# Rescheduling the batch round: next batch's token normalisation moved ahead of the key–value stage, and two value-convolution taps moved into the previous round

A Trainium2 kernel in raw Bass, reviewed for correctness before it was run.

## The reference

~~~python
import numpy as np
import jax
import jax.numpy as jnp
def _softmax(x, axis=-1):
    return jax.nn.softmax(x, axis=axis)
def _gelu(x):
    return jax.nn.gelu(x, approximate=True)
def _silu(x):
    return jax.nn.silu(x)
def _sigmoid(x):
    return jax.nn.sigmoid(x)
def _layernorm(x, axis=-1, eps=1e-05):
    m = jnp.mean(x, axis=axis, keepdims=True)
    v = jnp.var(x, axis=axis, keepdims=True)
    return (x - m) / jnp.sqrt(v + eps)
def _scatter_add(tgt, idx, src, axis=0):
    return tgt.at[idx].add(src)
def _segment_sum(src, seg, n):
    return jax.ops.segment_sum(src, seg, n)
kernel_name = 'mk_metaformer_d1_conv_nchw384_r4_c982e1'
def setup_inputs(seed: int=0):
    np.random.seed(seed)
    _w = jnp.asarray
    def _rec_inputs():
        import jax
        import jax.numpy as jnp
        _gk = jax.random.key(seed)
        x = -9.309e-05 + 1 * jax.random.normal(jax.random.fold_in(_gk, 1), (4, 96, 56, 56), jnp.float32)
        return x
    x = _rec_inputs()
    def _L0_conv_setup():
        import jax, jax.numpy as jnp
        import numpy as np
        from jax import lax
        B, C, H, W = (4, 96, 56, 56)
        NH, HC, STRIDE = (12, 32, 2)
        SCALE = HC ** (-0.5)
        def _dwconv(x, w, b, stride):
            y = lax.conv_general_dilated(x, w, (stride, stride), [(1, 1), (1, 1)], dimension_numbers=('NCHW', 'OIHW', 'NCHW'), feature_group_count=x.shape[1])
            return y + b[None, :, None, None]
        def _grid_sample_bilinear(value, grid):
            Hh, Ww = (value.shape[2], value.shape[3])
            ix = (grid[..., 0] + 1.0) * 0.5 * (Ww - 1)
            iy = (grid[..., 1] + 1.0) * 0.5 * (Hh - 1)
            x0 = jnp.floor(ix)
            y0 = jnp.floor(iy)
            wx = ix - x0
            wy = iy - y0
            x0i = jnp.clip(x0, 0, Ww - 1).astype(jnp.int32)
            x1i = jnp.clip(x0 + 1, 0, Ww - 1).astype(jnp.int32)
            y0i = jnp.clip(y0, 0, Hh - 1).astype(jnp.int32)
            y1i = jnp.clip(y0 + 1, 0, Hh - 1).astype(jnp.int32)
            def per_b(img, y0i, y1i, x0i, x1i, wx, wy):
                v00 = img[:, y0i, x0i]
                v01 = img[:, y0i, x1i]
                v10 = img[:, y1i, x0i]
                v11 = img[:, y1i, x1i]
                return v00 * (1 - wx) * (1 - wy) + v01 * wx * (1 - wy) + v10 * (1 - wx) * wy + v11 * wx * wy
            return jax.vmap(per_b)(value, y0i, y1i, x0i, x1i, wx, wy)
        def _ref_points(Hk, Wk):
            ref_y = jnp.linspace(0.5, Hk - 0.5, Hk)
            ref_x = jnp.linspace(0.5, Wk - 0.5, Wk)
            ry, rx = jnp.meshgrid(ref_y, ref_x, indexing='ij')
            return jnp.stack([ry / Hk * 2 - 1, rx / Wk * 2 - 1], axis=-1)
        key = jax.random.key(seed)
        ks = jax.random.split(key, 10)
        s = 0.05
        return {'x': jax.random.normal(ks[0], (B, C, H, W), jnp.float32), 'w_v': jax.random.normal(ks[1], (C, 1, 3, 3), jnp.float32) * s, 'b_v': jnp.zeros((C,), jnp.float32), 'w_q': jax.random.normal(ks[2], (C, 1, 3, 3), jnp.float32) * s, 'b_q': jnp.zeros((C,), jnp.float32), 'w_k': jax.random.normal(ks[3], (C, 1, 3, 3), jnp.float32) * s, 'b_k': jnp.zeros((C,), jnp.float32), 'w_off1': jax.random.normal(ks[4], (C, 1, 3, 3), jnp.float32) * s, 'b_off1': jnp.zeros((C,), jnp.float32), 'ln_g': jnp.ones((C,), jnp.float32), 'ln_b': jnp.zeros((C,), jnp.float32), 'w_off2': jax.random.normal(ks[5], (2, C), jnp.float32) * s, 'w_out': jax.random.normal(ks[6], (C, C), jnp.float32) * s}
    _L0_conv_all = _L0_conv_setup()
    _L0_conv_in = {k: v for k, v in _L0_conv_all.items() if k in ('w_v', 'b_v', 'w_q', 'b_q', 'w_k', 'b_k', 'w_off1', 'b_off1', 'ln_g', 'ln_b', 'w_off2', 'w_out')}
    del _L0_conv_all
    def _L0_ffn_setup():
        import jax, jax.numpy as jnp
        import numpy as np
        NUM_EXPERTS = 4
        TOP_K = 2
        DIM = 96
        HID = 4 * DIM
        key = jax.random.key(seed)
        ks = jax.random.split(key, 5)
        B, S = (16, 512)
        scale_in = 1.0 / np.sqrt(DIM)
        scale_hid = 1.0 / np.sqrt(HID)
        return {'x': jax.random.normal(ks[0], (B, S, DIM), dtype=jnp.float32), 'gate_w': jax.random.normal(ks[1], (DIM, NUM_EXPERTS), dtype=jnp.float32) * scale_in, 'gate_b': jnp.zeros((NUM_EXPERTS,), dtype=jnp.float32), 'w1': jax.random.normal(ks[2], (NUM_EXPERTS, DIM, HID), dtype=jnp.float32) * scale_in, 'b1': jnp.zeros((NUM_EXPERTS, HID), dtype=jnp.float32), 'w2': jax.random.normal(ks[3], (NUM_EXPERTS, HID, DIM), dtype=jnp.float32) * scale_hid, 'b2': jnp.zeros((NUM_EXPERTS, DIM), dtype=jnp.float32)}
    _L0_ffn_all = _L0_ffn_setup()
    _L0_ffn_in = {k: v for k, v in _L0_ffn_all.items() if k in ('gate_w', 'gate_b', 'w1', 'b1', 'w2', 'b2')}
    del _L0_ffn_all
    return {'x': x, 'L0_conv_w_v': _L0_conv_in['w_v'], 'L0_conv_b_v': _L0_conv_in['b_v'], 'L0_conv_w_q': _L0_conv_in['w_q'], 'L0_conv_b_q': _L0_conv_in['b_q'], 'L0_conv_w_k': _L0_conv_in['w_k'], 'L0_conv_b_k': _L0_conv_in['b_k'], 'L0_conv_w_off1': _L0_conv_in['w_off1'], 'L0_conv_b_off1': _L0_conv_in['b_off1'], 'L0_conv_ln_g': _L0_conv_in['ln_g'], 'L0_conv_ln_b': _L0_conv_in['ln_b'], 'L0_conv_w_off2': _L0_conv_in['w_off2'], 'L0_conv_w_out': _L0_conv_in['w_out'], 'L0_ffn_gate_w': _L0_ffn_in['gate_w'], 'L0_ffn_gate_b': _L0_ffn_in['gate_b'], 'L0_ffn_w1': _L0_ffn_in['w1'], 'L0_ffn_b1': _L0_ffn_in['b1'], 'L0_ffn_w2': _L0_ffn_in['w2'], 'L0_ffn_b2': _L0_ffn_in['b2']}
def reference(x, L0_conv_w_v, L0_conv_b_v, L0_conv_w_q, L0_conv_b_q, L0_conv_w_k, L0_conv_b_k, L0_conv_w_off1, L0_conv_b_off1, L0_conv_ln_g, L0_conv_ln_b, L0_conv_w_off2, L0_conv_w_out, L0_ffn_gate_w, L0_ffn_gate_b, L0_ffn_w1, L0_ffn_b1, L0_ffn_w2, L0_ffn_b2):
    import jax
    import jax.numpy as jnp
    def _L0_conv_ref(x, w_v, b_v, w_q, b_q, w_k, b_k, w_off1, b_off1, ln_g, ln_b, w_off2, w_out):
        import jax, jax.numpy as jnp
        import numpy as np
        from jax import lax
        B, C, H, W = (4, 96, 56, 56)
        NH, HC, STRIDE = (12, 32, 2)
        SCALE = HC ** (-0.5)
        def _dwconv(x, w, b, stride):
            y = lax.conv_general_dilated(x, w, (stride, stride), [(1, 1), (1, 1)], dimension_numbers=('NCHW', 'OIHW', 'NCHW'), feature_group_count=x.shape[1])
            return y + b[None, :, None, None]
        def _grid_sample_bilinear(value, grid):
            Hh, Ww = (value.shape[2], value.shape[3])
            ix = (grid[..., 0] + 1.0) * 0.5 * (Ww - 1)
            iy = (grid[..., 1] + 1.0) * 0.5 * (Hh - 1)
            x0 = jnp.floor(ix)
            y0 = jnp.floor(iy)
            wx = ix - x0
            wy = iy - y0
            x0i = jnp.clip(x0, 0, Ww - 1).astype(jnp.int32)
            x1i = jnp.clip(x0 + 1, 0, Ww - 1).astype(jnp.int32)
            y0i = jnp.clip(y0, 0, Hh - 1).astype(jnp.int32)
            y1i = jnp.clip(y0 + 1, 0, Hh - 1).astype(jnp.int32)
            def per_b(img, y0i, y1i, x0i, x1i, wx, wy):
                v00 = img[:, y0i, x0i]
                v01 = img[:, y0i, x1i]
                v10 = img[:, y1i, x0i]
                v11 = img[:, y1i, x1i]
                return v00 * (1 - wx) * (1 - wy) + v01 * wx * (1 - wy) + v10 * (1 - wx) * wy + v11 * wx * wy
            return jax.vmap(per_b)(value, y0i, y1i, x0i, x1i, wx, wy)
        def _ref_points(Hk, Wk):
            ref_y = jnp.linspace(0.5, Hk - 0.5, Hk)
            ref_x = jnp.linspace(0.5, Wk - 0.5, Wk)
            ry, rx = jnp.meshgrid(ref_y, ref_x, indexing='ij')
            return jnp.stack([ry / Hk * 2 - 1, rx / Wk * 2 - 1], axis=-1)
        Bx, Cx, Hx, Wx = x.shape
        value = _dwconv(x, w_v, b_v, 1)
        query = _dwconv(x, w_q, b_q, 1).reshape(Bx * NH, HC, -1)
        key = _dwconv(x, w_k, b_k, STRIDE).reshape(Bx * NH, HC, -1)
        off = _dwconv(x, w_off1, b_off1, STRIDE)
        o = jnp.transpose(off, (0, 2, 3, 1))
        mu = o.mean(-1, keepdims=True)
        var = o.var(-1, keepdims=True)
        o = (o - mu) / jnp.sqrt(var + 1e-05) * ln_g + ln_b
        o = jax.nn.gelu(o, approximate=False)
        offset = jnp.einsum('bhwc,pc->bhwp', o, w_off2)
        Hk, Wk = (offset.shape[1], offset.shape[2])
        ref = _ref_points(Hk, Wk)[None]
        pos = jnp.tanh(offset + ref)
        grid = pos[..., ::-1]
        v_sampled = _grid_sample_bilinear(value, grid)
        v_sampled = v_sampled.reshape(Bx * NH, HC, -1)
        attn = jnp.einsum('bcm,bcn->bmn', query, key) * SCALE
        out = jnp.einsum('bmn,bcn->bcm', attn, v_sampled)
        out = out.reshape(Bx, Cx, Hx, Wx)
        y = jnp.einsum('bchw,oc->bohw', out, w_out)
        return y
    def _L0_ffn_ref(x, gate_w, gate_b, w1, b1, w2, b2):
        import jax, jax.numpy as jnp
        import numpy as np
        NUM_EXPERTS = 4
        TOP_K = 2
        DIM = 96
        HID = 4 * DIM
        scores = jnp.einsum('bsd,de->bse', x, gate_w) + gate_b
        probs = jax.nn.softmax(scores, axis=-1)
        topk_vals, topk_idx = jax.lax.top_k(probs, TOP_K)
        mask = jnp.sum(jax.nn.one_hot(topk_idx, NUM_EXPERTS, dtype=probs.dtype), axis=-2)
        masked = probs * mask
        masked = masked / (jnp.sum(masked, axis=-1, keepdims=True) + 1e-09)
        h = jax.nn.gelu(jnp.einsum('bsd,edh->ebsh', x, w1) + b1[:, None, None, :], approximate=False)
        y = jnp.einsum('ebsh,ehd->ebsd', h, w2) + b2[:, None, None, :]
        out = jnp.einsum('bse,ebsd->bsd', masked, y)
        return out
    def _gn(v, G=32, eps=1e-05):
        B_, C_, H_, W_ = v.shape
        g = v.reshape(B_, G, C_ // G, H_, W_)
        m = jnp.mean(g, axis=(2, 3, 4), keepdims=True)
        s = jnp.var(g, axis=(2, 3, 4), keepdims=True)
        return ((g - m) / jnp.sqrt(s + eps)).reshape(v.shape)
    def _ln_c(v, eps=1e-06):
        m = jnp.mean(v, axis=1, keepdims=True)
        s = jnp.var(v, axis=1, keepdims=True)
        return (v - m) / jnp.sqrt(s + eps)
    def _ln_t(v, eps=1e-05):
        m = jnp.mean(v, axis=-1, keepdims=True)
        s = jnp.var(v, axis=-1, keepdims=True)
        return (v - m) / jnp.sqrt(s + eps)
    def _to_tokens(v):
        B_, C_, H_, W_ = v.shape
        return v.reshape(B_, C_, H_ * W_).transpose(0, 2, 1)
    def _from_tokens(t, like):
        B_, C_, H_, W_ = like.shape
        return t.transpose(0, 2, 1).reshape(B_, C_, H_, W_)
    x = x + _L0_conv_ref(_ln_c(x), L0_conv_w_v, L0_conv_b_v, L0_conv_w_q, L0_conv_b_q, L0_conv_w_k, L0_conv_b_k, L0_conv_w_off1, L0_conv_b_off1, L0_conv_ln_g, L0_conv_ln_b, L0_conv_w_off2, L0_conv_w_out)
    t = _to_tokens(x)
    t = t + _L0_ffn_ref(_ln_t(t), L0_ffn_gate_w, L0_ffn_gate_b, L0_ffn_w1, L0_ffn_b1, L0_ffn_w2, L0_ffn_b2)
    x = _from_tokens(t, x)
    return x
_drawn_inputs = setup_inputs
def setup_inputs(seed=0):
    import zlib
    import numpy as np
    out = dict(_drawn_inputs(seed))
    spreads = {'L0_conv_b_v': (0.0, 0.1),
     'L0_conv_b_q': (0.0, 0.1),
     'L0_conv_b_k': (0.0, 0.1),
     'L0_conv_b_off1': (0.0, 0.1),
     'L0_conv_ln_g': (1.0, 0.2),
     'L0_conv_ln_b': (0.0, 0.1),
     'L0_ffn_gate_b': (0.0, 0.1),
     'L0_ffn_b1': (0.0, 0.1),
     'L0_ffn_b2': (0.0, 0.1)}
    factors = {}
    for name, (base, spread) in spreads.items():
        noise = np.random.default_rng([zlib.crc32(name.encode()), seed]).standard_normal(out[name].shape)
        drawn = base * np.exp(spread * noise) if base else spread * noise
        out[name] = jnp.asarray(drawn.astype(out[name].dtype))
    for name, factor in factors.items():
        out[name] = (out[name] * factor).astype(out[name].dtype)
    return out
~~~

## The kernel before

This version passed the check below.

Parts that the change does not touch are left out, as marked.

~~~python
import concourse.bass as bass
from concourse import mybir
from contextlib import ExitStack
BATCH, C, H, W = 4, 96, 56, 56
PIX = H * W
HK, WK = H // 2, W // 2
SAMPLES = HK * WK
HEADS, HC = 12, 32
CH_PER_HEAD = C // HEADS
QUARTERS = HC // CH_PER_HEAD
QPIX = PIX // QUARTERS
SCALE = HC ** -0.5
EXPERTS, HID = 4, 4 * C
LN1_EPS, OFF_EPS, LN2_EPS = 1e-6, 1e-5, 1e-5
TP = 112
NT = PIX // TP
GRP = 4
NG = NT // GRP
GPIX = GRP * TP
SP = 98
NS = SAMPLES // SP
YPIX = QPIX // 2
NY = PIX // YPIX
HCH = 128
NCH = EXPERTS * HID // HCH
CPE = HID // HCH
TAPS = 9
PAIRS = PIX // 2
ODD_BASE = PAIRS + 1
TABLE_ROWS = ODD_BASE + PAIRS
def jobs(name, number):
    return [(name, g) for g in range(number)]
ACT_HEAD = jobs("xT", NG) + jobs("xc", NG) + jobs("offT", 2) + jobs("keyT", 2) + jobs("offc", 2)
ACT_REST = (jobs("valT", NG) + jobs("xT", NG) + jobs("mix", QUARTERS) + jobs("xc", NG) + jobs("offT", 2)
            + jobs("x1T", NG) + jobs("keyT", 2) + jobs("offc", 2) + jobs("x1c", NG) + jobs("gateT", 1))
DVE_HEAD = jobs("offs", 1)
DVE_REST = jobs("kv", QUARTERS) + jobs("y", NY) + jobs("offs", 1) + jobs("score", 1)
HEAD_STEPS, REST_STEPS = 73, 154
CHUNKS = NG * NCH
OUTPUTS = NG * EXPERTS
FREE_OUTPUTS = EXPERTS
NORM_DVE = 4
GATHER_AFTER = 2
QUERY_AHEAD = 3
GATES_US = 8
ROUND = [("valT", 31, 5), ("xT", 14, 5), ("kv", 20, 7.8), ("xc", 14, 5), ("y", 6, 23), ("offT", 23, 1.5),
         ("x1T", 0, 5), ("keyT", 0, 1.5), ("offc", 7, 1.5), ("offs", 3, 1.3), ("x1c", 8, 5), ("tanh", 4, 0),
         ("score", 9, 7), ("exp", 8, 0), ("gateT", 8, 0.5)]
LAST_ROUND = [("valT", 31, 5), ("kv", 34, 7.8), ("y", 8, 23), ("x1T", 22, 5), ("x1c", 12, 5),
              ("score", 9, 7), ("exp", 2, 0), ("gateT", 6, 0.5)]
CHUNK_US, OUTPUT_US = 1.31, 0.62
NOT_BY_DVE = ("offs", "xT")
class Plan:
    def __init__(self, stages):
        self.at, self.dve_us = {}, {}
        dve_us = pe_us = since = 0.0
        chunk = CHUNK_US - OUTPUT_US / CPE
        stretch = (CHUNKS * chunk + sum(pe for _, _, pe in stages)) / sum(dve for _, dve, _ in stages)
        for name, dve, pe in stages:
            dve_us += dve * stretch
            since += dve
            room = (dve_us - pe_us) / chunk
            self.at[name] = min(CHUNKS, max([0, round(room)] + list(self.at.values())))
            pe_us += pe
            if name not in NOT_BY_DVE:
                self.dve_us[name] = since
                since = 0.0
    def outputs(self, name):
        return max(0, (self.at[name] - 1) // CPE - 1)
PLAN, LAST_PLAN = Plan(ROUND), Plan(LAST_ROUND)
for plan in (PLAN, LAST_PLAN):
    assert EXPERTS * (GATHER_AFTER + 1) <= plan.outputs("kv")
    assert plan.outputs("valT") < EXPERTS * (GATHER_AFTER + 2)
def build(nc, t, out):
    f32, f32r, i32 = mybir.dt.float32, mybir.dt.float32r, mybir.dt.int32
    ALU, ACT, AX = mybir.AluOpType, mybir.ActivationFunctionType, mybir.AxisListType
    table = nc.dram_tensor("value_table", (TABLE_ROWS, 2 * C), f32, kind="Internal").ap()
    gates = nc.dram_tensor("gate_rows", (BATCH * NG, EXPERTS * GPIX), f32, kind="Internal").ap()
    with ExitStack() as ctx:
        def sb(name, shape, dt=f32):
            return ctx.enter_context(nc.sbuf_tensor(name, shape, dt))
        def pb(name, shape):
            return ctx.enter_context(nc.psum_tensor(name, shape, f32))
        def sem(name):
            return ctx.enter_context(nc.semaphore(name))
        ident = sb("ident", [128, 128])
        head_mask = sb("head_mask", [C, C])
        ref = sb("ref", [SP, NS, 2])
        conv_w = sb("conv_w", [C, 4, TAPS])
        conv_b = sb("conv_b", [C, 4])
        ln_gb = sb("ln_gb", [C, 2])
# ... lines 92 to 101 left out
        x = sb("x", [C, PIX])
        xT = sb("xT", [TP, NT, C])
        valT = xT
        xpad = sb("xpad", [C, H + 2, W + 2])
        big = sb("big", [128, PIX])
        w1 = big[0:C, 0:EXPERTS * HID]
        val = big[0:C, :].rearrange("c (h w) -> c h w", h=H)
        got = big[0:SP, 0:NS * 4 * C].rearrange("p (n r a c) -> p n r a c", n=NS, r=2, a=2)
        xc = big[0:C, :]
        query = sb("query", [C, H, W])
        key_area = sb("key_area", [128, SAMPLES])
# ... lines 113 to 116 left out
        off = off_area[0:C, 0, 0:SAMPLES].rearrange("c (h w) -> c h w", h=HK)
        offT = off_area[0:SP, 0, SAMPLES:SAMPLES + NS * C].rearrange("p (n c) -> p n c", n=NS)
        offg = off_area[0:C, 1, 0:SAMPLES]
        kv = off_area[0:C, 0, 0:QUARTERS * QUARTERS * C].rearrange("c (q k d) -> c q k d", q=QUARTERS, k=QUARTERS)
        mix = off_area[0:C, 1, 0:QUARTERS * QUARTERS * C].rearrange("c (q k d) -> c q k d", q=QUARTERS, k=QUARTERS)
        st = sb("st", [128, NT, 6])
        sa = sb("sa", [128, NT])
# ... lines 124 to 147 left out
        gate = sb("gate", [TP, NG, EXPERTS, GRP])
        gateT = sb("gateT", [NT * EXPERTS, TP])
        x1 = sb("x1", [C, 2, PIX])
        xh = sb("xh", [C, 2 * PIX], f32r)
# ... lines 152 to 168 left out
        dve_step = sem("dve_step")
        x_stats = sem("x_stats")
        x_normed = sem("x_normed")
        x_normed_act = sem("x_normed_act")
        pad_zero = sem("pad_zero")
        off_conv = sem("off_conv")
        key_conv = sem("key_conv")
        val_conv = sem("val_conv")
        query_conv = sem("query_conv")
        off_normed = sem("off_normed")
# ... lines 179 to 204 left out
        NCONST = 16 * (len(consts) + 1)
        def job(head, rest, b, name, g=0):
# ... lines 207 to 215 left out
            return i % 2, b * len(rest) + i + 1
        assert len(ACT_REST) % 2 == len(DVE_REST) % 2 == 0
        def act_job(b, name, g=0):
            return job(ACT_HEAD, ACT_REST, b, name, g)
        def dve_job(b, name, g=0):
            return job(DVE_HEAD, DVE_REST, b, name, g)
# ... lines 222 to 237 left out
        def _(sp):
            def load_xs(b):
                if b < BATCH:
                    if b > 0:
                        sp.wait_ge(act_done, acted(b - 1, "xT", NG - 1))
                    sp.dma_start(xs[:, :], x_rows[b * C:(b + 1) * C, :]).then_inc(xs_in, 16)
            def load_x(b):
                if b < BATCH:
                    if b > 0:
                        sp.wait_ge(x1_kept, 16 * b)
                        sp.wait_ge(act_done, acted(b - 1, "x1T", NG - 1))
                    sp.dma_start(x[:, :], x_rows[b * C:(b + 1) * C, :]).then_inc(x_in, 16)
            def keep_x1(b):
# ... lines 251 to 289 left out
        def _(pe):
# ... lines 291 to 298 left out
            def transposes(bank, ins, size, n):
                for k, piece in enumerate(ins):
                    last = nc.tensor.transpose(bank[0:n, k * size:(k + 1) * size], piece, ident[0:size, 0:size])
                return last
            def channels_back(b, name, normed, normed_act):
                for g in range(NG):
                    if g < NORM_DVE:
# ... lines 306 to 308 left out
                    bank = act_bank(b, name, g)
                    transposes(bank, [xT[:, GRP * g + k, :] for k in range(GRP)], TP, C).then_inc(act_full, 1)
            def x_to_tokens(b):
                pe.wait_ge(xs_in, b * 16 + 16)
                for g in range(NG):
                    bank = act_bank(b, "xT", g)
                    transposes(bank, [xs[:, (GRP * g + k) * TP:(GRP * g + k + 1) * TP] for k in range(GRP)], C, TP).then_inc(act_full, 1)
            def to_samples(b, name, src, ready):
                pe.wait_ge(ready, b + 1)
                src = src.rearrange("c h w -> c (h w)")
                for g in range(2):
                    bank = act_bank(b, name, g)
                    transposes(bank, [src[:, (4 * g + k) * SP:(4 * g + k + 1) * SP] for k in range(4)], C, SP).then_inc(act_full, 1)
            def off_to_channels(b):
                pe.wait_ge(off_normed, b + 1)
                for g in range(2):
                    bank = act_bank(b, "offc", g)
                    transposes(bank, [offT[:, 4 * g + k, :] for k in range(4)], SP, C).then_inc(act_full, 1)
            def offsets(b):
                pe.wait_ge(act_done, acted(b, "offc", 1))
                bank = dve_bank(b, "offs")
                for k in range(NS):
                    last = nc.tensor.matmul(bank[0:SP, 2 * k:2 * k + 2], offg[:, k * SP:(k + 1) * SP], woff2[:, :], start=True, stop=True)
                last.then_inc(dve_full, 1)
            def head(b):
                x_to_tokens(b)
                channels_back(b, "xc", x_normed, x_normed_act)
                to_samples(b, "offT", off, off_conv)
                to_samples(b, "keyT", key, key_conv)
                off_to_channels(b)
                offsets(b)
            def rest(b, with_head, plan, chunks_to):
                chunks_to(plan.at["valT"])
                pe.wait_ge(val_conv, b + 1)
                valf = val.rearrange("c h w -> c (h w)").rearrange("c (p t) -> c t p", t=NT)
                for g in range(NG):
                    bank = act_bank(b, "valT", g)
                    transposes(bank, [valf[:, GRP * g + k, :] for k in range(GRP)], C, TP).then_inc(act_full, 1)
                if with_head:
                    chunks_to(plan.at["xT"])
                    x_to_tokens(b + 1)
                chunks_to(plan.at["kv"])
                keyq = keyT[:, :, :].rearrange("p (q h) c -> p h q c", h=2)
                for q in range(QUARTERS):
                    pe.wait_ge(sampled, b * QUARTERS + q + 1)
                    bank = dve_bank(b, "kv", q)
                    for h in range(2):
                        last = nc.tensor.matmul(bank[0:C, 0:QUARTERS * C], vs[:, 2 * q + h, :], keyq[:, h], start=(h == 0), stop=(h == 1))
                    last.then_inc(dve_full, 1)
                for q in range(QUARTERS):
                    pe.wait_ge(dve_done, dved(b, "kv", q))
                    bank = act_bank(b, "mix", q)
                    for k in range(QUARTERS):
                        last = nc.tensor.matmul(bank[0:C, k * C:(k + 1) * C], kv[:, q, k, :], wout[:, :], start=True, stop=True)
                    last.then_inc(act_full, 1)
                if with_head:
                    chunks_to(plan.at["xc"])
                    channels_back(b + 1, "xc", x_normed, x_normed_act)
                chunks_to(plan.at["y"])
                pe.wait_ge(query_conv, b + 1)
                queryf = query[:, :, :].rearrange("c h w -> c (h w)")
                for n in range(NY):
                    q, h = n // 2, n % 2
                    pe.wait_ge(act_done, acted(b, "mix", q))
                    bank = dve_bank(b, "y", n)
                    for k in range(QUARTERS):
                        last = nc.tensor.matmul(bank[0:C, 0:YPIX], mix[:, q, k, :], queryf[:, k * QPIX + h * YPIX:k * QPIX + (h + 1) * YPIX],
                                                start=(k == 0), stop=(k == QUARTERS - 1))
                    last.then_inc(dve_full, 1)
                if with_head:
                    chunks_to(plan.at["offT"])
                    to_samples(b + 1, "offT", off, off_conv)
                chunks_to(plan.at["x1T"])
                for g in range(NG):
                    pe.wait_ge(dve_done, dved(b, "y", min(NY - 1, ((g + 1) * GPIX - 1) // YPIX)))
                    bank = act_bank(b, "x1T", g)
                    transposes(bank, [x[:, (GRP * g + k) * TP:(GRP * g + k + 1) * TP] for k in range(GRP)], C, TP).then_inc(act_full, 1)
                if with_head:
                    chunks_to(plan.at["keyT"])
                    to_samples(b + 1, "keyT", key, key_conv)
                    chunks_to(plan.at["offc"])
                    off_to_channels(b + 1)
                    chunks_to(plan.at["offs"])
                    offsets(b + 1)
                chunks_to(plan.at["x1c"])
                channels_back(b, "x1c", x1_normed, x1_normed_act)
                chunks_to(plan.at["score"])
                pe.wait_ge(act_done, acted(b, "x1c", NG - 1))
                bank = dve_bank(b, "score")
                for k in range(NT):
                    last = nc.tensor.matmul(bank[0:TP, EXPERTS * k:EXPERTS * (k + 1)], xc[:, k * TP:(k + 1) * TP], gate_w[:, :], start=True, stop=True)
                last.then_inc(dve_full, 1)
                chunks_to(plan.at["gateT"])
                pe.wait_ge(gate_ready, b + 1)
                bank = act_bank(b, "gateT")
                transposes(bank, [gate[:, :, :, :].rearrange("p g e s -> p (g e s)")], TP, NT * EXPERTS).then_inc(act_full, 1)
            def experts(b):
                issued = [0]
                def second(k):
# ... lines 408 to 412 left out
                    nc.tensor.matmul(py[e % 2][0:C, 0:GPIX], w2[:, c, :], hid[:, k % 3, :], start=(j == 0), stop=(j == CPE - 1)).then_inc(hid_used, 1)
                def issue_to(end):
                    while issued[0] < end:
                        k = issued[0]
                        g, c = k // NCH, k % NCH
# ... lines 418 to 446 left out
        def _(act):
# ... lines 448 to 454 left out
            def normalise(b, stats, normed):
                act.wait_ge(stats, b + 1)
                for k in range(NORM_DVE * GRP, NT):
                    last = nc.scalar.activation(xT[:, k, :], xT[:, k, :], ACT.Identity, bias=shift[0:TP, k:k + 1], scale=rstd[0:TP, k:k + 1])
                    if k % GRP == GRP - 1:
                        last.then_inc(normed, 1)
            def x_to_tokens(b):
                for g in range(NG):
                    empty(b, "xT", g, xT[:, GRP * g:GRP * (g + 1), :], TP, GRP * C)
            def padded(b):
                normalise(b, x_stats, x_normed_act)
                for g in range(NG):
                    r = g * GPIX // W
                    empty(b, "xc", g, xpad[:, 1 + r:1 + r + GPIX // W, 1:1 + W], C, GPIX)
            def off_to_samples(b):
                for g in range(2):
                    empty(b, "offT", g, offT[:, 4 * g:4 * g + 4, :], SP, 4 * C)
            def key_to_samples(b):
                for g in range(2):
                    empty(b, "keyT", g, keyT[:, 4 * g:4 * g + 4, :], SP, 4 * C, scale=SCALE)
            def off_gelu(b):
                for g in range(2):
                    i, full = act_job(b, "offc", g)
                    act.wait_ge(act_full, full)
                    nc.scalar.activation(offg[:, g * 4 * SP:(g + 1) * 4 * SP], pa[i][0:C, 0:4 * SP], ACT.Gelu, bias=ln_gb[:, 1:2], scale=ln_gb[:, 0:1]).then_inc(act_done, 1)
            def limit_positions(b):
                act.wait_ge(pos_raw, b + 1)
                nc.scalar.activation(pt[:, :, :], pz[:, :, :], ACT.Tanh).then_inc(pos_tanh, 1)
            def head(b):
                x_to_tokens(b)
                padded(b)
                off_to_samples(b)
                key_to_samples(b)
                off_gelu(b)
                limit_positions(b)
            def rest(b, with_head, plan, gelus_to):
                gelus_to(plan.at["valT"])
                for g in range(NG):
                    empty(b, "valT", g, valT[:, GRP * g:GRP * (g + 1), :], TP, GRP * C)
                act.wait_ge(act_done, acted(b, "valT", NG - 1))
                for start in (0, ODD_BASE * 2 * C - C):
                    act.dma_start(flat[start:start + PIX * C].rearrange("(p k) -> p k", p=TP),
                                  valT[:, :, :].rearrange("p t c -> p (t c)")).then_inc(table_out, 16)
                if with_head:
                    gelus_to(plan.at["xT"])
                    act.wait_ge(table_out, 32 * (b + 1))
                    x_to_tokens(b + 1)
                gelus_to(plan.at["kv"])
                for q in range(QUARTERS):
                    empty(b, "mix", q, mix[:, q, :, :], C, QUARTERS * C)
                if with_head:
                    gelus_to(plan.at["xc"])
                    padded(b + 1)
                    gelus_to(plan.at["offT"])
                    off_to_samples(b + 1)
                gelus_to(plan.at["x1T"])
                for g in range(NG):
                    empty(b, "x1T", g, xT[:, GRP * g:GRP * (g + 1), :], TP, GRP * C)
                if with_head:
                    gelus_to(plan.at["keyT"])
                    key_to_samples(b + 1)
                    gelus_to(plan.at["offc"])
                    off_gelu(b + 1)
                gelus_to(plan.at["x1c"])
                normalise(b, x1_stats, x1_normed_act)
                for g in range(NG):
                    empty(b, "x1c", g, xc[:, g * GPIX:(g + 1) * GPIX], C, GPIX)
                if with_head:
                    gelus_to(plan.at["tanh"])
                    limit_positions(b + 1)
                gelus_to(plan.at["exp"])
                act.wait_ge(score_ready, b + 1)
                nc.scalar.activation(ex[:, :, :], sc[:, :, :], ACT.Exp).then_inc(score_exp, 1)
                gelus_to(plan.at["gateT"])
                empty(b, "gateT", 0, gateT[:, :], NT * EXPERTS, TP)
                act.wait_ge(act_done, acted(b, "gateT"))
                act.dma_start(gate_rows(b), gateT[:, :]).then_inc(gate_out, 16)
            def experts(b):
                done = [0]
                def gelus_to(end):
                    while done[0] < end:
                        k = done[0]
                        act.wait_ge(hid_full, b * CHUNKS + k + 1)
                        nc.scalar.activation(hid[:, k % 3, :], ph[k % 2][:, 0:GPIX], ACT.Gelu, bias=b1[:, k % NCH:k % NCH + 1]).then_inc(hid_act, 1)
                        done[0] += 1
                return gelus_to
            act.wait_ge(pad_zero, 1)
            act.wait_ge(consts_in, NCONST)
            head(0)
            rest(0, True, PLAN, lambda number: None)
            with act.Fori(0, BATCH - 2) as b:
                gelus_to = experts(b)
                rest(b + 1, True, PLAN, gelus_to)
                gelus_to(CHUNKS)
            gelus_to = experts(BATCH - 2)
            rest(BATCH - 1, False, LAST_PLAN, gelus_to)
            gelus_to(CHUNKS)
            experts(BATCH - 1)(CHUNKS)
        @blk.vector
        def _(dve):
# ... lines 555 to 567 left out
            BASE = 1
# ... lines 569 to 573 left out
            def statistics(np_, nt, eps, turn):
                S = lambda k: st[0:np_, 0:nt, k]
                A = lambda m: m[0:np_, 0:nt]
# ... lines 577 to 589 left out
                turn(1.9)
            def norm_tokens(b, name, back, eps, stats, normed, turn):
                for g in range(NG):
                    dve.wait_ge(act_done, acted(b, name, g))
                    for k in range(GRP * g, GRP * (g + 1)):
                        last = v.bn_stats(st[0:TP, k, :], xT[:, k, :])
                    turn(0.7)
                link(last)
# ... lines 598 to 600 left out
                for k in range(NORM_DVE * GRP):
                    last = v.tensor_scalar(xT[:, k, :], xT[:, k, :], mean[0:TP, k:k + 1], rstd[0:TP, k:k + 1], ALU.subtract, ALU.mult)
                    if k % GRP == GRP - 1:
                        last.then_inc(normed, 1)
                turn(3.0)
            def tap(i, k, dst, stride, ready):
                dy, dx = k // 3, k % 3
                src = xpad[:, dy:dy + H:stride, dx:dx + W:stride]
                if k == 0:
                    link(v.tensor_scalar(dst, src, conv_w[:, i, 0:1], conv_b[:, i:i + 1], ALU.mult, ALU.add))
                elif k < TAPS - 1:
                    link(v.scalar_tensor_tensor(dst, src, conv_w[:, i, k:k + 1], dst, ALU.mult, ALU.add))
                else:
                    v.scalar_tensor_tensor(dst, src, conv_w[:, i, k:k + 1], dst, ALU.mult, ALU.add).then_inc(ready, 1)
            def off_key_tap(k):
                if k < TAPS:
                    tap(0, k, off, 2, off_conv)
                else:
                    tap(1, k - TAPS, key, 2, key_conv)
            def floor(dst, src, big, m=1.0):
                link(v.tensor_scalar(dst, src, m, 8388608.0, ALU.mult, ALU.add))
# ... lines 622 to 624 left out
            def normalise_off(b, turn):
                for g in range(2):
                    dve.wait_ge(act_done, acted(b, "offT", g))
                    for k in range(4 * g, 4 * g + 4):
                        last = v.bn_stats(st[0:SP, k, :], offT[:, k, :])
                link(last)
                statistics(SP, NS, OFF_EPS, turn)
                turn(3.0, "offc")
                for k in range(NS):
                    last = v.tensor_scalar(offT[:, k, :], offT[:, k, :], mean[0:SP, k:k + 1], rstd[0:SP, k:k + 1], ALU.subtract, ALU.mult)
                last.then_inc(off_normed, 1)
            def raw_positions(b, turn):
                dve.wait_ge(dve_full, dved(b, "offs"))
                v.tensor_tensor(pz[:, :, :], pd[dve_job(b, "offs")[0]][0:SP, 0:2 * NS].rearrange("p (n k) -> p n k", k=2), ref[:, :, :], ALU.add).then_inc(dve_done, 1)
                dve.wait_ge(dve_done, dved(b, "offs"))
                turn(0.2, "tanh")
                v.tensor_copy(gt[:, :, :], pz[:, :, :]).then_inc(pos_raw, 1)
            def positions(b):
                dve.wait_ge(pos_tanh, b + 1)
                link(v.tensor_scalar(pos[:, :, :], pt[:, :, :], 1.0, 0.5 * (W - 1), ALU.add, ALU.mult))
                floor(fl[:, :, :], pos[:, :, :], gt[:, :, :])
                link(v.tensor_scalar(fl[:, :, :], fl[:, :, :], float(W - 2), None, ALU.min))
                step(v.tensor_tensor(wf[:, :, :], pos[:, :, :], fl[:, :, :], ALU.subtract))
                floor(hx[:, :], fl[:, :, 1], hg[:, :], 0.5)
                link(v.tensor_scalar(ix[:, :], fl[:, :, 1], float(ODD_BASE), None, ALU.mult))
                link(v.scalar_tensor_tensor(ix[:, :], hx[:, :], 1.0 - 2.0 * ODD_BASE, ix[:, :], ALU.mult, ALU.add))
                link(v.scalar_tensor_tensor(ix[:, :], fl[:, :, 0], float(W // 2), ix[:, :], ALU.mult, ALU.add))
                v.tensor_copy(rows[:, 0, :], ix[:, :])
                v.tensor_scalar(rows[:, 1, :], ix[:, :], float(W // 2), None, ALU.add).then_inc(rows_ready, 1)
                link(v.tensor_scalar(wi[:, :, :], wf[:, :, :], -1.0, 1.0, ALU.mult, ALU.add))
                for r, a in enumerate((wi, wf)):
                    for c, d in enumerate((wi, wf)):
                        last = v.tensor_tensor(w4[:, :, r, c], a[:, :, 0], d[:, :, 1], ALU.mult)
                link(last)
            def query_tap(k):
                tap(3, k, query[:, :, :], 1, query_conv)
            def head(b):
                norm_tokens(b, "xT", "xc", LN1_EPS, x_stats, x_normed, no_turn)
                dve.wait_ge(act_done, acted(b, "xc", NG - 1))
                for k in range(2 * TAPS):
                    off_key_tap(k)
                query_tap(0)
                normalise_off(b, no_turn)
                query_tap(1)
                raw_positions(b, no_turn)
                for k in range(2, QUERY_AHEAD):
                    query_tap(k)
                positions(b)
                assert n[0] == HEAD_STEPS, n[0]
            def rest(b, with_head, turn):
                n[0] = 0
                base[0] = b * REST_STEPS + HEAD_STEPS + BASE
                for k in range(TAPS):
                    turn(3.3, "valT" if k == TAPS - 1 else None)
                    tap(2, k, val, 1, val_conv)
                for k in range(QUERY_AHEAD, TAPS):
                    turn(3.3)
                    query_tap(k)
                turn(0.0, "kv")
                dve.wait_ge(gathered, (b + 1) * 16 * 2 * NS)
                counts = {}
                for r in range(2):
                    for c in range(2):
                        for k in range(NS):
                            w = w4[:, k, r, c:c + 1]
                            if r == c == 0:
                                counts[k] = step(v.tensor_scalar(vs[:, k, :], got[:, k, r, c, :], w, None, ALU.mult))
                                continue
                            need(counts[k])
                            ins = v.scalar_tensor_tensor(vs[:, k, :], got[:, k, r, c, :], w, vs[:, k, :], ALU.mult, ALU.add)
                            if (r, c) != (1, 1):
                                counts[k] = step(ins)
                            elif k % 2:
                                ins.then_inc(sampled, 1)
                for q in range(QUARTERS):
                    dve.wait_ge(dve_full, dved(b, "kv", q))
                    v.tensor_tensor(kv[:, q, :, :], pd[dve_job(b, "kv", q)[0]][0:C, 0:QUARTERS * C].rearrange("c (k d) -> c k d", d=C),
                                    head_mask[:, :].rearrange("c (o d) -> c o d", o=1).to_broadcast([C, QUARTERS, C]), ALU.mult).then_inc(dve_done, 1)
                if with_head:
                    norm_tokens(b + 1, "xT", "xc", LN1_EPS, x_stats, x_normed, turn)
                turn(0.0, "y")
                dve.wait_ge(x_in, (b + 1) * 16)
                if with_head:
                    dve.wait_ge(act_done, acted(b + 1, "xc", NG - 1))
                for m in range(NY):
                    if with_head:
                        off_key_tap(2 * m)
                        off_key_tap(2 * m + 1)
                    dve.wait_ge(dve_full, dved(b, "y", m))
                    px = slice(m * YPIX, (m + 1) * YPIX)
                    v.tensor_tensor(x[:, px], pd[dve_job(b, "y", m)[0]][0:C, 0:YPIX], x[:, px], ALU.add).then_inc(dve_done, 1)
                if with_head:
                    off_key_tap(2 * NY)
                    off_key_tap(2 * NY + 1)
                    turn(0.0, "offT")
                turn(0.0, "x1T")
                if with_head:
                    turn(0.0, "keyT")
                    normalise_off(b + 1, turn)
                norm_tokens(b, "x1T", "x1c", LN2_EPS, x1_stats, x1_normed, turn)
                if with_head:
                    raw_positions(b + 1, turn)
                    for k in range(QUERY_AHEAD - 1):
                        turn(3.3)
                        query_tap(k)
                for g in range(NG):
                    dve.wait_ge(act_done, acted(b, "x1c", g))
                    px = slice(g * GPIX, (g + 1) * GPIX)
                    to = bass.ds(half(b) + g * GPIX, GPIX)
                    link(v.tensor_copy(xh[:, to], xc[:, px]))
                    v.tensor_tensor(xl[:, to], xc[:, px], xh[:, to].bitcast(f32), ALU.subtract).then_inc(x_split, 1)
                    turn(0.9)
                turn(0.0, "score")
                if with_head:
                    positions(b + 1)
                dve.wait_ge(dve_full, dved(b, "score"))
                full = lambda m: m[:, :].rearrange("p (t o) -> p t o", o=1).to_broadcast([TP, NT, EXPERTS])
                v.tensor_tensor(sc[:, :, :], pd[dve_job(b, "score")[0]][0:TP, 0:NT * EXPERTS].rearrange("p (t e) -> p t e", e=EXPERTS),
                                gate_b[:, :].rearrange("p (o e) -> p o e", o=1).to_broadcast([TP, NT, EXPERTS]), ALU.add).then_inc(dve_done, 1)
                dve.wait_ge(dve_done, dved(b, "score"))
                link(v.tensor_reduce(mx[:, :], sc[:, :, :], AX.X, ALU.max))
                turn(0.8, "exp")
                v.tensor_tensor(sc[:, :, :], sc[:, :, :], full(mx), ALU.subtract).then_inc(score_ready, 1)
                if with_head:
                    query_tap(QUERY_AHEAD - 1)
                    turn(3.3)
                dve.wait_ge(score_exp, b + 1)
                link(v.tensor_reduce(mx[:, :], ex[:, :, :], AX.X, ALU.add))
                link(v.reciprocal(mx[:, :], mx[:, :]))
                link(v.tensor_tensor(ex[:, :, :], ex[:, :, :], full(mx), ALU.mult))
                for e in range(EXPERTS):
                    last = v.memset(rank[:, :, e], float(e))
                link(last)
                for d in range(1, EXPERTS):
                    m = EXPERTS - d
                    link(v.tensor_tensor(cmp[:, :, 0:m], ex[:, :, d:], ex[:, :, 0:m], ALU.is_gt))
                    link(v.tensor_tensor(rank[:, :, 0:m], rank[:, :, 0:m], cmp[:, :, 0:m], ALU.add))
                    link(v.tensor_tensor(rank[:, :, d:], rank[:, :, d:], cmp[:, :, 0:m], ALU.subtract))
                link(v.scalar_tensor_tensor(ex[:, :, :], rank[:, :, :], 1.5, ex[:, :, :], ALU.is_lt, ALU.mult))
                link(v.tensor_reduce(mx[:, :], ex[:, :, :], AX.X, ALU.add))
                link(v.tensor_scalar(mx[:, :], mx[:, :], 1e-9, None, ALU.add))
                link(v.reciprocal(mx[:, :], mx[:, :]))
                turn(2.5, "gateT")
                v.tensor_tensor(gate[:, :, :, :].rearrange("p g e s -> p g s e"), ex[:, :, :].rearrange("p (g s) e -> p g s e", s=GRP),
                                mx[:, :].rearrange("p (g s o) -> p g s o", s=GRP, o=1).to_broadcast([TP, NG, GRP, EXPERTS]), ALU.mult).then_inc(gate_ready, 1)
                assert n[0] == REST_STEPS or not with_head, n[0]
            def experts(b):
                done = [0]
                def outputs_to(end):
                    while done[0] < end:
                        g, e = done[0] // EXPERTS, done[0] % EXPERTS
                        dve.wait_ge(hid_used, b * CHUNKS + (done[0] + 1) * CPE)
                        if e % 2 == 0:
                            dve.wait_ge(gate_in[e // 2], 16 * (b * NG + g + 1))
                        dve.wait_ge(ye_summed, b * OUTPUTS + done[0] + 1)
                        v.scalar_tensor_tensor(ye[:, e, :], py[e % 2][0:C, 0:GPIX], b2[:, e:e + 1], gate_all[:, e, :], ALU.add, ALU.mult).then_inc(ye_ready, 1)
                        done[0] += 1
                return outputs_to
            def beside(plan, outputs_to):
                stages = list(plan.dve_us)
                at, spent = [0], [0.0]
                def turn(us, name=None):
                    spent[0] += us
                    if at[0] < len(stages):
                        this = stages[at[0]]
                        before = plan.outputs(stages[at[0] - 1]) if at[0] else 0
                        late = 0 if at[0] else GATES_US
                        part = min(1.0, max(0.0, spent[0] - late) / max(plan.dve_us[this] - late, 1.0))
                        outputs_to(before + int((plan.outputs(this) - before) * part))
                    if name:
                        assert this == name, (this, name)
                        outputs_to(plan.outputs(name))
                        at[0] += 1
                        spent[0] = 0.0
                return turn
            def no_turn(us, name=None):
                pass
# ... lines 802 to 839 left out
def kernel(**inputs):
# ... lines 841 to 849 left out
    arrays = {
# ... lines 851 to 853 left out
        "ref": ref.astype(f),
        "conv_w": np.stack([a[f"L0_conv_w_{k}"].reshape(C, TAPS) for k in conv], axis=1),
        "conv_b": np.stack([a[f"L0_conv_b_{k}"] for k in conv], axis=1),
        "ln_gb": np.stack([a["L0_conv_ln_g"], a["L0_conv_ln_b"]], axis=1),
# ... lines 858 to 868 left out
    t = {k[3:]: nc.dram_tensor(k, v.shape, mybir.dt.from_np(v.dtype), kind="ExternalInput").ap() for k, v in arrays.items()}
    out = nc.dram_tensor("out", (BATCH, C, H, W), mybir.dt.float32, kind="ExternalOutput").ap()
# ... lines 871 to 874 left out
~~~

## The change

The Vector engine should have useful work while the gathers for the current batch are in flight. The next batch's LayerNorm statistics and its return to the padded image (`xc`) therefore move in front of `kv`, on all three compute engines and in the `ACT_REST` job list. The first `VALUE_AHEAD = 2` taps of the value convolution run at the end of the previous round, so `valT` and the gathers start earlier. The `ROUND` and `LAST_ROUND` cost tables are retuned and gain an `end` stage.

~~~diff
--- before.py
+++ after.py
@@ -30,25 +30,27 @@
 TABLE_ROWS = ODD_BASE + PAIRS
 def jobs(name, number):
     return [(name, g) for g in range(number)]
 ACT_HEAD = jobs("xT", NG) + jobs("xc", NG) + jobs("offT", 2) + jobs("keyT", 2) + jobs("offc", 2)
-ACT_REST = (jobs("valT", NG) + jobs("xT", NG) + jobs("mix", QUARTERS) + jobs("xc", NG) + jobs("offT", 2)
+ACT_REST = (jobs("valT", NG) + jobs("xT", NG) + jobs("xc", NG) + jobs("mix", QUARTERS) + jobs("offT", 2)
             + jobs("x1T", NG) + jobs("keyT", 2) + jobs("offc", 2) + jobs("x1c", NG) + jobs("gateT", 1))
 DVE_HEAD = jobs("offs", 1)
 DVE_REST = jobs("kv", QUARTERS) + jobs("y", NY) + jobs("offs", 1) + jobs("score", 1)
-HEAD_STEPS, REST_STEPS = 73, 154
+HEAD_STEPS, REST_STEPS = 75, 154
 CHUNKS = NG * NCH
 OUTPUTS = NG * EXPERTS
 FREE_OUTPUTS = EXPERTS
 NORM_DVE = 4
 GATHER_AFTER = 2
 QUERY_AHEAD = 3
+VALUE_AHEAD = 2
+VALT = 3.4 * (9 - VALUE_AHEAD)
 GATES_US = 8
-ROUND = [("valT", 31, 5), ("xT", 14, 5), ("kv", 20, 7.8), ("xc", 14, 5), ("y", 6, 23), ("offT", 23, 1.5),
+ROUND = [("valT", VALT, 5), ("xT", 14, 5), ("xc", 18, 5), ("kv", 14, 7.8), ("y", 3, 23), ("offT", 22, 1.5),
          ("x1T", 0, 5), ("keyT", 0, 1.5), ("offc", 7, 1.5), ("offs", 3, 1.3), ("x1c", 8, 5), ("tanh", 4, 0),
-         ("score", 9, 7), ("exp", 8, 0), ("gateT", 8, 0.5)]
-LAST_ROUND = [("valT", 31, 5), ("kv", 34, 7.8), ("y", 8, 23), ("x1T", 22, 5), ("x1c", 12, 5),
-              ("score", 9, 7), ("exp", 2, 0), ("gateT", 6, 0.5)]
+         ("score", 9, 7), ("exp", 6, 0), ("gateT", 7, 0.5), ("end", 10, 0)]
+LAST_ROUND = [("valT", VALT, 5), ("kv", 36, 7.8), ("y", 3, 23), ("x1T", 22, 5), ("x1c", 12, 5),
+              ("score", 9, 7), ("exp", 2, 0), ("gateT", 6, 0.5), ("end", 1, 0)]
 CHUNK_US, OUTPUT_US = 1.31, 0.62
 NOT_BY_DVE = ("offs", "xT")
 class Plan:
     def __init__(self, stages):
@@ -346,8 +348,10 @@
                     transposes(bank, [valf[:, GRP * g + k, :] for k in range(GRP)], C, TP).then_inc(act_full, 1)
                 if with_head:
                     chunks_to(plan.at["xT"])
                     x_to_tokens(b + 1)
+                    chunks_to(plan.at["xc"])
+                    channels_back(b + 1, "xc", x_normed, x_normed_act)
                 chunks_to(plan.at["kv"])
                 keyq = keyT[:, :, :].rearrange("p (q h) c -> p h q c", h=2)
                 for q in range(QUARTERS):
                     pe.wait_ge(sampled, b * QUARTERS + q + 1)
@@ -360,11 +364,8 @@
                     bank = act_bank(b, "mix", q)
                     for k in range(QUARTERS):
                         last = nc.tensor.matmul(bank[0:C, k * C:(k + 1) * C], kv[:, q, k, :], wout[:, :], start=True, stop=True)
                     last.then_inc(act_full, 1)
-                if with_head:
-                    chunks_to(plan.at["xc"])
-                    channels_back(b + 1, "xc", x_normed, x_normed_act)
                 chunks_to(plan.at["y"])
                 pe.wait_ge(query_conv, b + 1)
                 queryf = query[:, :, :].rearrange("c h w -> c (h w)")
                 for n in range(NY):
@@ -498,14 +499,14 @@
                 if with_head:
                     gelus_to(plan.at["xT"])
                     act.wait_ge(table_out, 32 * (b + 1))
                     x_to_tokens(b + 1)
+                    gelus_to(plan.at["xc"])
+                    padded(b + 1)
                 gelus_to(plan.at["kv"])
                 for q in range(QUARTERS):
                     empty(b, "mix", q, mix[:, q, :, :], C, QUARTERS * C)
                 if with_head:
-                    gelus_to(plan.at["xc"])
-                    padded(b + 1)
                     gelus_to(plan.at["offT"])
                     off_to_samples(b + 1)
                 gelus_to(plan.at["x1T"])
                 for g in range(NG):
@@ -655,8 +656,10 @@
                 for r, a in enumerate((wi, wf)):
                     for c, d in enumerate((wi, wf)):
                         last = v.tensor_tensor(w4[:, :, r, c], a[:, :, 0], d[:, :, 1], ALU.mult)
                 link(last)
+            def value_tap(k):
+                tap(2, k, val, 1, val_conv)
             def query_tap(k):
                 tap(3, k, query[:, :, :], 1, query_conv)
             def head(b):
                 norm_tokens(b, "xT", "xc", LN1_EPS, x_stats, x_normed, no_turn)
@@ -669,19 +672,23 @@
                 raw_positions(b, no_turn)
                 for k in range(2, QUERY_AHEAD):
                     query_tap(k)
                 positions(b)
+                for k in range(VALUE_AHEAD):
+                    value_tap(k)
                 assert n[0] == HEAD_STEPS, n[0]
             def rest(b, with_head, turn):
                 n[0] = 0
                 base[0] = b * REST_STEPS + HEAD_STEPS + BASE
-                for k in range(TAPS):
+                for k in range(VALUE_AHEAD, TAPS):
                     turn(3.3, "valT" if k == TAPS - 1 else None)
-                    tap(2, k, val, 1, val_conv)
+                    value_tap(k)
                 for k in range(QUERY_AHEAD, TAPS):
                     turn(3.3)
                     query_tap(k)
-                turn(0.0, "kv")
+                if with_head:
+                    norm_tokens(b + 1, "xT", "xc", LN1_EPS, x_stats, x_normed, turn)
+                turn(6.0, "kv")
                 dve.wait_ge(gathered, (b + 1) * 16 * 2 * NS)
                 counts = {}
                 for r in range(2):
                     for c in range(2):
@@ -699,10 +706,8 @@
                 for q in range(QUARTERS):
                     dve.wait_ge(dve_full, dved(b, "kv", q))
                     v.tensor_tensor(kv[:, q, :, :], pd[dve_job(b, "kv", q)[0]][0:C, 0:QUARTERS * C].rearrange("c (k d) -> c k d", d=C),
                                     head_mask[:, :].rearrange("c (o d) -> c o d", o=1).to_broadcast([C, QUARTERS, C]), ALU.mult).then_inc(dve_done, 1)
-                if with_head:
-                    norm_tokens(b + 1, "xT", "xc", LN1_EPS, x_stats, x_normed, turn)
                 turn(0.0, "y")
                 dve.wait_ge(x_in, (b + 1) * 16)
                 if with_head:
                     dve.wait_ge(act_done, acted(b + 1, "xc", NG - 1))
@@ -766,8 +771,13 @@
                 link(v.reciprocal(mx[:, :], mx[:, :]))
                 turn(2.5, "gateT")
                 v.tensor_tensor(gate[:, :, :, :].rearrange("p g e s -> p g s e"), ex[:, :, :].rearrange("p (g s) e -> p g s e", s=GRP),
                                 mx[:, :].rearrange("p (g s o) -> p g s o", s=GRP, o=1).to_broadcast([TP, NG, GRP, EXPERTS]), ALU.mult).then_inc(gate_ready, 1)
+                if with_head:
+                    for k in range(VALUE_AHEAD):
+                        turn(3.3)
+                        value_tap(k)
+                turn(0.0, "end")
                 assert n[0] == REST_STEPS or not with_head, n[0]
             def experts(b):
                 done = [0]
                 def outputs_to(end):
~~~

## The check

The check is the build for the chip, then a run in the instruction-level simulator with its race detector on. The run must end, and the outputs must be finite and agree with the reference within bounds. The ways it can end:

A. it passes
B. a data race: two accesses to the same memory (SBUF, PSUM or DRAM) that nothing orders, a PSUM bank conflict among them
C. a semaphore race: a wait that different increments can meet, or an increment or clear that is not ordered with a wait and can change what the wait sees
D. deadlock or hang: instructions wait on each other for ever, whether the build finds the cycle, the simulator stops, or the run times out
E. NaN or inf turns up in an output or on the way
F. wrong values: finite, but they differ from the reference by more than the check allows
G. a read of memory that was never written or still holds another tile's data, or an access out of bounds
H. the build refuses the kernel: no space, an operand or instruction that the hardware rules do not allow, or a check of the builder such as low-precision accumulation
I. the chip stops the program with an error

## The review, before the run

**Job order and banks.** The PE and ACT bodies now both run valT, xT, xc, mix, offT, x1T, keyT, offc, x1c, gateT. That matches the new `ACT_REST`, so `pa` bank parity and `act_done` counts stay consistent. `DVE_REST` is unchanged, and so is the DVE order kv, y, offs, score.

**Step counts.** Two linked taps are added to the head: 73 + 2 = 75. A round with a head loses two linked taps at its start and gains two at its end, so 154 stands. `val_conv` is incremented only by tap 8, once per batch.

**Plan.** For `ROUND` the stretch is about 1.087. This gives `at` of valT 23, xT 33, xc 46, kv 55 and y 55. `outputs("valT")` is 6 (< 16) and `outputs("kv")` is 17 (≥ 12). For `LAST_ROUND` they are 7 and 20. The asserts hold. DVE turn names follow the stage order, including `end`.

**Deadlock.** Before DVE waits for `xT(b+1)` it has issued about 10 outputs. PE needs about 9 to reach chunk 33. The xT stage itself depends only on ACT, `xs_in` and `table_out`. No cycle found.

**`big`.** The early value taps overwrite `xc`. PE's score read is covered by `dve.wait_ge(dve_full, dved(b, "score"))`, and DVE's own split comes earlier, with DVE's own `link` waits in between. In `head(0)` they overwrite `w1`. Its split is not shown, but `BASE = 1` ahead of the head suggests it is already done.

**`xpad`.** `padded(b+1)` waits for `x_stats`, which DVE raises after its last query tap of batch b. Safe.

**`mean`, `rstd`, `shift`.** `normalise_off` still follows DVE's wait on the last `xc` job. Safe.

**`off_area`: the least trustworthy place.** Two views share the first columns of plane 0:
- `off = off_area[0:C, 0, 0:SAMPLES]` covers columns 0–783.
- `kv = off_area[0:C, 0, 0:QUARTERS * QUARTERS * C]` covers columns 0–1535.

So `off` covers all of kv quarters 0 and 1 and the first 16 columns of quarter 2. PE reads `kv[:, q, k, :]` in the mix matmuls. DVE writes `off` for batch b+1 with `off_key_tap(0)` and `off_key_tap(1)` at m = 0, before the first `dve_full` wait for y.

The wait that kept these apart is `dve.wait_ge(act_done, acted(b + 1, "xc", NG - 1))`. In the old list, mix held jobs 15–18 of the round and xc held 19–25. Reaching job 25 therefore proved that every mix product had been read and emptied. In the new list, xc holds 15–21 and mix holds 22–25. The same line now waits only for job 21, before any mix job, and is normally satisfied on arrival.

Nothing else fills the gap:
- DVE's last kv evacuation waits for `dve_full` of kv 3, which PE issues before mix 0.
- `x_in` is an old load.
- `turn(0.0, "y")` adds no wait, because `outputs("y")` equals `outputs("kv")` = 17.
- The first round runs no expert chunks, so it should have no output waits at all.

The windows really overlap. PE finishes kv 3 and starts mix 0 and mix 1, and mix 2 must wait for ACT to empty mix 0's bank. Meanwhile DVE needs roughly half a microsecond for kv 3's 384 columns, then starts tap 0 over 784 elements. Mix 1, and the first columns of mix 2, are read while `off` is being written. The engines have separate instruction streams ordered only by semaphores (the Trainium skill, "Trainium Architecture — The Big Picture"), so this is an unordered write against reads in SBUF. It appears already in `rest(0)`. Without a detector it would also corrupt `kv` and give wrong values.

The repair is a DVE wait on `acted(b, "mix", QUARTERS - 1)` before the first off tap.

**Plane 1.** `mix` and `offg` stay ordered, because PE issues y before offc.

Chances: A 3%, B 89%, C 1%, D 2%, E 0.5%, F 3%, G 0.5%, H 1%, I 0%.
Forecast: B.

## The result

The version failed with a data race.

~~~text
RaceCondition: Single-core race (core 0)
WRITE(off_area) without proper synchronization with prior op READ(off_area) which is PE instruction #181, but this WRITE is only synchronized with PE instructions through #180.
Prior Instruction I-523 :  PE Matmult wait:S[act_done]>=40 out=[dt.float32@pa1_set:[[512, 96], [1, 96]]] in=[dt.float32@wout_set:[[96, 96], [1, 96]], dt.float32@off_area_set:[[3136, 96], [1, 96]]] start_tensor_calc=True stop_tensor_calc=True tile_size=(128, 128) tile_position=(0, 0) 
Current Instruction I-5029 : DVE TensorScalarPtr wait:S[act_done]>=41 out=[dt.float32@off_area_set:[[3136, 96], [1, 784]]] in=[dt.float32@xpad_set:[[3364, 96], [116, 28], [2, 28]], dt.float32@conv_w_set:[[36, 96], [1, 1]], dt.float32@conv_b_set:[[4, 96], [1, 1]]] op0=AluOpType.mult reverse0=False op1=AluOpType.add reverse1=False apply_transpose=False is_tensor_scalar_addr=False is_scalar_tensor_tensor=False is_tensor_tensor_scan=False negate_second_output=False  update:S[dve_step]++1
~~~

## The repair

A later version passed the same check. Against the failing version:

~~~diff
--- before.py
+++ after.py
@@ -705,18 +705,19 @@
                                 ins.then_inc(sampled, 1)
                 for q in range(QUARTERS):
                     dve.wait_ge(dve_full, dved(b, "kv", q))
                     v.tensor_tensor(kv[:, q, :, :], pd[dve_job(b, "kv", q)[0]][0:C, 0:QUARTERS * C].rearrange("c (k d) -> c k d", d=C),
                                     head_mask[:, :].rearrange("c (o d) -> c o d", o=1).to_broadcast([C, QUARTERS, C]), ALU.mult).then_inc(dve_done, 1)
                 turn(0.0, "y")
                 dve.wait_ge(x_in, (b + 1) * 16)
                 if with_head:
                     dve.wait_ge(act_done, acted(b + 1, "xc", NG - 1))
+                    dve.wait_ge(act_full, acted(b, "mix", QUARTERS - 1))
                 for m in range(NY):
                     if with_head:
                         off_key_tap(2 * m)
                         off_key_tap(2 * m + 1)
                     dve.wait_ge(dve_full, dved(b, "y", m))
                     px = slice(m * YPIX, (m + 1) * YPIX)
                     v.tensor_tensor(x[:, px], pd[dve_job(b, "y", m)[0]][0:C, 0:YPIX], x[:, px], ALU.add).then_inc(dve_done, 1)
                 if with_head:
                     off_key_tap(2 * NY)
~~~

## Why

**The shared bytes.** `off = off_area[0:C, 0, 0:SAMPLES]` and `kv = off_area[0:C, 0, 0:QUARTERS * QUARTERS * C]` both start at column 0 of plane 0. `off` has 784 columns and a quarter of `kv` has 384. So `off` covers quarters 0 and 1 and 16 columns of quarter 2. PE reads `kv[:, q, k, :]` in the mix matmuls. DVE writes `off` for the next batch with the `off_key_tap` calls at the head of the `for m in range(NY)` loop.

**What used to order them.** Before the change, one wait ordered the two in round 0: `dve.wait_ge(act_done, acted(b + 1, "xc", NG - 1))`. `ACT_HEAD` holds 20 jobs. In round 0 of the old list, valT, xT and mix ended at job 38 and xc ended at 45. Waiting for 45 therefore implied that all four mix jobs had been computed and emptied. No printed line said so; the job order did.

**What the change did.** `jobs("xc", NG)` now stands before `jobs("mix", QUARTERS)`, and the PE and ACT bodies follow. In round 0 xc is jobs 35 to 41 and mix is 42 to 45. The same wait now asks for 41, which is the `wait:S[act_done]>=41` printed on I-5029. It says nothing about mix.

**Reading the message.** I-5029 writes 784 columns of `off_area` from a stride-2 view of `xpad` with `conv_w` and `conv_b`. That is tap 0 of the offset convolution.

PE's matmuls and transposes can be counted:
- The head issues 28 + 28 + 8 + 8 + 8 + 8 = 88.
- `rest(0)` adds 28 for valT, 28 for xT, 28 for xc and 8 for kv, which makes 180.

So #180 is the second matmul of kv 3, whose increment of `dve_full` DVE waited for. #181 is the first mix matmul. The rest of its line agrees: job 42 falls on `pa1` and needs job 40 emptied, hence `act_done>=40`. DVE is ordered behind PE exactly as far as kv 3, and the write touches what the next instruction reads.

The other waits do not help. `x_in` is a load, and the first `dve_full` wait for y comes after the taps of m = 0.

**The repair.** It is one line: `dve.wait_ge(act_full, acted(b, "mix", QUARTERS - 1))`. PE raises `act_full` once per job on the job's last matmul, and `off_gelu` waits on it with the same job number. In round 0 the number is 45. Reaching it means that mix 3's last matmul is complete, and matmuls complete in program order, so every read of `kv` is over before tap 0 starts.

Waiting on `act_full` rather than `act_done` is enough, because of the mix jobs' operands the offset taps overwrite `kv` and not `mix`. ACT's emptying of mix reads PSUM and writes plane 1. PE and ACT need nothing later from DVE to finish mix, and the repaired version passed, so no cycle arises.

This cures the fault rather than silencing the check: it supplies the order that the old job list gave through job order. The early value taps, the new step count, the plan tables and the `end` stage are all kept in the passing version and are not the cause.

**Not settled.** The checker reports missing order, so the run does not show that the write ever landed before a read. It names one pair; the other mix matmuls that read columns below 784, and the later rounds with a head, follow from the same code. Mix 3 reads columns that `off` does not cover. The operand offsets are not printed, so placing #181 rests on the count and on the wait value.

## On a chip

Yes, it could do harm: engines run in parallel unless a semaphore orders them, and unsynchronised access to the same memory is a real hazard (the Trainium skill, "Trainium Architecture — The Big Picture"). If tap 0 overtook the mix matmuls, part of `kv` would hold convolution values and the output would be finite but wrong. Whether the timing on a chip would let that happen is not shown.

## The review in hindsight

The review forecast B and named the right pair of accesses. The deciding step was to list the two views that share the first columns of plane 0 of `off_area`, and then to ask what the unchanged wait on `acted(b + 1, "xc", NG - 1)` had proved before the reorder and what it proves after. Its counts within the round (xc 15–21, mix 22–25) become 35–41 and 42–45 once the head's 20 jobs are added, which matches the printed 41. Its remark that DVE's last evacuation only reaches kv 3 is the tool's "through #180".

One part went further than the evidence. "The windows really overlap" and the claim that mix 1 and the first columns of mix 2 are read during the write are estimates of timing. The tool reported the first mix matmul, for lack of order, and its message does not say whether the accesses overlapped in time. The proposed wait on mix through `acted` would also order the accesses if it is put on `act_done`, but it is stronger than needed; the repair waits on `act_full`. The proposed form was not run.

## What to carry to other kernels

When jobs that share one counting semaphore are reordered, recompute the number behind every wait on it, and list which earlier jobs that number used to imply. A wait whose text did not change can lose a guarantee it gave only through job order. For each buffer with several views, name the last reader of the old view on each engine and the wait that holds back the first writer of the new one. If that wait names a different job, check what still orders the reader before it. Where nothing does, a wait on the semaphore that the reader's own instruction raises names the reader directly; check too that the reader needs nothing that comes after the new wait.
